# A change to a kernel

A Trainium2 kernel in raw Bass. Each change is traced through the code before it is run; then its result is given, and at the end why.

## The inputs

From the reference program:

~~~python
kernel_name = 'mk_gnn_resnorm_d4_gnn_r16_0c8bf1'
~~~

The reference program's inputs, by name, type and shape:

~~~text
x: float32 [6250, 256]
src: int32 [106250]
dst: int32 [106250]
edge_weight: float32 [106250]
L0_gnn_weight: float32 [256, 256]
L0_gnn_attn_l: float32 [4, 64]
L0_gnn_attn_r: float32 [4, 64]
L1_gnn_W: float32 [256, 256]
L2_gnn_W1: float32 [256, 256]
L2_gnn_b1: float32 [256]
L2_gnn_W2: float32 [256, 256]
L2_gnn_b2: float32 [256]
L3_gnn_W: float32 [256, 256]
~~~

## The kernel

This version passes the check below. Parts that the changes do not touch are left out, as marked.

~~~python
from contextlib import ExitStack
import concourse.bass as bass
from concourse import mybir
F32 = mybir.dt.float32
F32R = mybir.dt.float32r
BF16 = mybir.dt.bfloat16
I32 = mybir.dt.int32
U32 = mybir.dt.uint32
ALU = mybir.AluOpType
ACT = mybir.ActivationFunctionType
AX = mybir.AxisListType
N, D, E = 6250, 256, 106250
P = 128
NBK = 49
LAST = N - (NBK - 1) * P
EC = 831
ETAIL = E - (P - 1) * EC
NC = 18
# ... lines 19 to 21 left out
NPR = 25
NPOS = NPR + 1
# ... lines 24 to 26 left out
NDW = max(ND.values())
NBW = NBK - NDW
PITCH = 17
CB, NB = 2, 4
NBT = (NPOS + CB - 1) // CB
AHEAD, LEAD, SLACK = 6, 28, 24
EPS = 1e-5
NG, NM, NX = 7, 4, 4
# ... lines 35 to 38 left out
DB = 7
NDEG = (EC + 7) // 8
ROW_AT, WINDOW_AT, TURN_AT = 3, 8, (14, 15, 16)
DIGIT_AT = (22, 23, 24, 25, 26, 27, 28)
DEGREE_AT, ROOT_AT = 37, 44
# ... lines 44 to 50 stand in the diff
NHEAD = 2 * len(HEAD)
class Lane:
    def __init__(self, e):
        self.e, self.past = e, {}
    def wait_ge(self, sem, value):
        if value > self.past.get(sem, 0):
            self.past[sem] = value
            self.e.wait_ge(sem, value)
# ... lines 59 to 64 left out
def follow_first(groups, blocks_before):
    V_, S_, T_ = [], [], []
# ... lines 67 to 108 left out
def follow_late():
    V_, S_, T_ = [], [], []
# ... lines 111 to 166 left out
    done = [(NC * (b + 1), b) for b in range(chunks_of(p) // NC)]
    for i in range(NBK - chunks_of(p) // NC):
        done.append((min(k for k in range(chunks_of(p) + 1) if dense_of(p, k) >= NBK * (i + 1)), NB0[p] + i))
# ... lines 170 to 172 left out
def follow_pass(p):
    V_, S_, T_ = [], [], []
    for k, b in complete(p):
# ... lines 176 to 184 left out
        else:
# ... lines 186 to 189 left out
            S_.append((k, ("root", b)))
# ... lines 191 to 194 left out
            S_.append((k, ("normalize", b)))
            k += 1
        T_ += [(k, ("turn", b)), (k + 2, ("multiply", b))]
        S_ += [(k + 1, ("turned", b)), (k + 3, ("table", b))]
    return by_due(V_), by_due(S_), by_due(T_)
# ... lines 200 to 204 left out
def last_place(b, pair):
    return max(j for j in range(NPOS) if pair_at(b, j) == pair)
def build_order():
    dense = {(2 * d + 1) * NBK // (2 * NDW): NBW + d for d in range(NDW)}
    others = iter(range(NBW))
    return [dense[i] if i in dense else next(others) for i in range(NBK)]
BORDER = build_order()
def build_steps():
    V_, S_, T_ = [], [], []
# ... lines 214 to 222 stand in the diff
            T_.append((k + c * 14 // NC, ("permute", i, c)))
        S_.append((k + 15, ("cells", i)))
        k += 18
        for j in range(NPOS):
            at_ = k + j * PITCH // NPOS
            if j % CB == 0:
                V_.append((at_, ("pairhot", i, j // CB)))
                if b >= NBW:
                    S_.append((at_ + 1, ("third", i, j // CB)))
            T_.append((at_ + 1, ("pair", i, j)))
            pair = pair_at(b, j)
            whole = j == last_place(b, pair) and (pair % 2 == 1 or pair == NPR - 1)
            if whole:
                S_.append((at_ + 2, ("keep", i, pair // 2)))
            if b >= NBW:
                T_.append((at_ + 2, ("weigh", i, j)))
                if whole:
                    S_.append((at_ + 3, ("keepw", i, pair // 2)))
    V_.append((PITCH * NBK + NC, ("bad",)))
    return by_due(V_), by_due(S_), by_due(T_)
BUILD = build_steps()
def head_steps():
    V_, S_, T_ = [], [], []
# ... lines 246 to 260 left out
        for d, step in BUILD[engine]:
            out[d].append(step)
    if p == 3:
        for k, step in HEAD_STEPS[engine]:
# ... lines 265 to 283 left out
def general(nc, ctx, a, out, XS, TAB, settled):
    sb = lambda n, s, d=F32: ctx.enter_context(nc.sbuf_tensor(n, s, d))
# ... lines 286 to 303 left out
    GP = [ctx.enter_context(nc.psum_tensor(f"GP{i}", [P, 512], F32)) for i in range(8)]
# ... lines 305 to 309 left out
    pe0, n_ = {}, 2
# ... lines 311 to 315 left out
    at = {}
    part = lambda j: GP[j // 2][:, (j % 2) * D:(j % 2 + 1) * D]
    scale = {1: gd[0], 2: gd[1], 3: gd[1], 4: gd[2]}
    def vector(e):
        n = [0]
        def done(ins, name=None):
            ins.then_inc(s_gv, 1)
            n[0] += 1
            if name is not None:
                at[name] = n[0]
# ... lines 326 to 347 left out
        def sums(item, key, idx, weighted, take):
            for g, blocks in enumerate(groups):
                step(e.tensor_scalar, gkg[:, :], key[:, :], float(-g * GB * P), None, ALU.add, name=(item, g))
                base, p0 = n[0], pe0[item] + g * (EC + 1) + 1
                with e.Fori(0, EC) as i:
# ... lines 353 to 356 left out
                    e.wait_ge(s_gv, i * 4 + (base + 3))
                    if weighted:
                        e.tensor_scalar(gM[:, :], giota[:, :], gkc[:, 0:1], gR[:, 1:2], ALU.is_equal, ALU.mult).then_inc(s_gv, 1)
                    else:
                        e.tensor_scalar(gM[:, :], giota[:, :], gkc[:, 0:1], None, ALU.is_equal).then_inc(s_gv, 1)
# ... lines 362 to 430 left out
    def tensor(e):
# ... lines 432 to 441 left out
        def sums(item, rows, width):
            for g, blocks in enumerate(groups):
                base = at[item, g]
                e.wait_ge(s_gv, base)
                for i in range(7):
                    ins = e.matmul(GP[i][:, :], gz[:, 0:P], gz[:, :], start=True, stop=True)
                ins.then_inc(s_gp, 1)
                with e.Fori(0, EC) as i:
                    e.wait_ge(s_gv, i * 4 + (base + 4))
                    if item[0] == "sum":
                        e.wait_ge(s_gg[item[1]], i * 16 + 16 * (g * EC + 1))
                    for j in range(len(blocks)):
                        ins = e.matmul(part(j)[:, 0:width], gM[:, j * P:(j + 1) * P], rows[:, 0:width], start=False, stop=True,
                                       skip_group_check=True)
                    ins.then_inc(s_gp, 1)
# ... lines 457 to 472 left out
    def gpsimd(e):
        e.wait_ge(s_gv, at["begin"])
        e.iota(giota[:, :], [[1, GB * P]], base=0, channel_multiplier=0, allow_small_or_imprecise_dtypes=True).then_inc(s_gi, 1)
        e.iota(gpid[:, :], [[1, 1]], base=0, channel_multiplier=1, allow_small_or_imprecise_dtypes=True).then_inc(s_gi, 1)
        e.memset(gone[:, :], 1.0).then_inc(s_gq, 1)
        for q in (1, 2, 3, 4):
            e.wait_ge(s_gs, 16 * NBK * q)
            e.wait_ge(s_gz, 16 * 4)
            for g in range(len(groups)):
                base = at[("sum", q), g]
                with e.Fori(0, EC) as i:
                    e.wait_ge(s_gv, i * 4 + (base + 3))
# ... lines 485 to 492 left out
        for t_, n_ in ((gki[0], "dst"), (gki[1], "src"), (gw, "edge_weight")):
# ... lines 494 to 497 left out
        for t_, n_ in zip(gW, ("L1_gnn_W", "L2_gnn_W1", "L2_gnn_W2", "L3_gnn_W")):
            dma(t_[:, :, :], a[n_].rearrange("(t p) d -> p t d", p=P), s_gd)
        for t_, n_ in zip(gb, ("L2_gnn_b1", "L2_gnn_b2")):
# ... lines 501 to 512 left out
def program(nc, a, out):
# ... lines 514 to 519 left out
    with ExitStack() as ctx:
        flag = ctx.enter_context(nc.sbuf_tensor("flag", [1, 1], I32))
        named = {}
        def sem(n):
            if n not in named:
                named[n] = ctx.enter_context(nc.semaphore(n))
            return named[n]
# ... lines 527 to 529 left out
        sb = tiles(whole)
        X = sb("X", [P, NBK, D])
# ... lines 532 to 535 left out
        d1, d2, d3 = (sb(f"d{i}", [P, NBK]) for i in range(3))
        rstd = rq[4]
        bank = [whole.enter_context(nc.psum_tensor(f"PS{i}", [P, 512], F32)) for i in range(8)]
        PA, PT, PH, PR, PC = bank[0:2], bank[2], bank[3], bank[4], bank[5]
        PB = [bank[6], bank[7]]
        half = lambda t_, i: t_[:, (i % 2) * D:(i % 2 + 1) * D]
# ... lines 542 to 544 left out
        sb = tiles(last)
        HH = sb("HH", [P, 2, NBK, D], F32R)
# ... lines 547 to 550 left out
        sb = tiles(passes)
        H = sb("H", [P, NBK, D])
        rows4 = ExitStack()
        sb = tiles(rows4)
# ... lines 555 to 557 left out
        sb = tiles(early)
        win = sb("win", [P, 3, HC * P], I32)
        fst, rowi = sb("fst", [P, 2], I32), sb("rowi", [P, 1], U32)
        fstf, row98, o98, part, thr = (sb(n_, [P, 1]) for n_ in ("fstf", "row98", "o98", "part", "thr"))
        irep16 = sb("irep16", [P, 16, 6], BF16)
        dhb = [sb(f"dhb{i}", [P, 3 * DB, 16, 6], BF16) for i in range(2)]
        dha = [sb(f"dha{i}", [P, 3 * DB, 8, 6], BF16) for i in range(2)]
        adig, bdig = sb("adig", [P, NBK, NC], BF16), sb("bdig", [P, NBK, NC], BF16)
        ti = sb("ti", [P, NBK, NC], I32)
        pick8 = sb("pick8", [P, 8, P])
        mask6 = sb("mask6", [P, 8, 6])
        m6 = sb("m6", [P, DB, 48])
        dsum = sb("dsum", [P, NBK, 8])
        W1 = sb("Wt0", [P, 2, D])
        al, alb = sb("al", [P, NBK, 4]), sb("alb", [P, NBK, 4])
        amx, asum = sb("amx", [P, NBK]), sb("asum", [P, NBK])
        srcN, dstN = sb("srcN", [P, NBK], U32), sb("dstN", [P, NBK], U32)
        cnt = sb("cnt", [P, 2 * NBK])
        off98, pi = sb("off98", [P, 1]), [sb(f"pi{i}", [P, 1], I32) for i in range(3)]
        st98, sti = sb("st98", [P, 1]), sb("sti", [P, 1], U32)
        degI, dkI = sb("degI", [P, NBK]), sb("dkI", [P, NBK])
        keyi = sb("keyi", [P, EC], I32)
        early.close()
        late = ExitStack()
        sb = tiles(late)
        keyS = sb("keyS", [P, EC], I32)
        tS = [sb(f"tS{i}", [P, EC], I32) for i in range(2)]
        hi, lof = sb("hi", [P, EC], BF16), sb("lof", [P, EC], BF16)
        irep2, irep49 = sb("irep2", [P, P, 2], BF16), sb("irep49", [P, NBK, 8], BF16)
# ... lines 587 to 597 stand in the diff
        atp = [sb(f"atp{i}", [P, 512], BF16) for i in range(4)]
        wdoh = [sb(f"wdoh{i}", [P, 3, P, CB], BF16) for i in range(NB)]
        awp = [sb(f"awp{i}", [P, 512]) for i in range(3)]
        atf = [sb(f"atf{i}", [P, 512]) for i in range(2)]
        fill = sb("fill", [P, FILL_B])
        pay2 = sb("pay2", [P, NBK, 2, NC], BF16)
        pieces = ExitStack()
        sb = tiles(pieces)
        aw = [sb(f"aw{i}", [P, 7, P]) for i in range(NAW)]
        pieces.close()
        sb = tiles(passes)
        slots = sb("slots", [P, NBK, NC])
        clb = [sb(f"clb{i}", [P, 5, NPOS], BF16) for i in range(2)]
        clf = [sb(f"clf{i}", [P, NPOS]) for i in range(2)]
        clw = [sb(f"clw{i}", [P, NPOS]) for i in range(2)]
        payw = sb("payw", [P, NDW, 3, NC], BF16)
# ... lines 614 to 619 stand in the diff
        onehots = ExitStack()
        M = [tiles(onehots)(f"M{i}", [P, P]) for i in range(NM)]
        onehots.close()
        Mr = [sb(f"Mr{i}", [P, P], F32R) for i in range(NM)]
# ... lines 624 to 636 left out
        R = [sb(f"R{i}", [P, 2 * D], F32R) for i in range(NR - 1)]
        turned2 = ExitStack()
        xT += [tiles(turned2)(f"xT{i}", [P, 2, P]) for i in range(NX // 2, NX)]
        turned2.close()
        R.append(sb(f"R{NR - 1}", [P, 2 * D], F32R))
        tot, bad, ok = sb("tot", [P, 1]), sb("bad", [P, 1]), sb("ok", [P, 2])
        rt = [sb(f"rt{i}", [P, NBK]) for i in range(4)]
# ... lines 644 to 649 stand in the diff
        KW = win[0:2 * NBK, 2, :].bitcast(F32)
        s_v = sem("s_v")
        at = {}
        s_io, s_tr, s_xt, s_pj, s_ev = sem("s_io"), sem("s_tr"), sem("s_xt"), sem("s_pj"), sem("s_ev")
        s_mm, s_nt, s_st, s_wn, s_tot = sem("s_mm"), sem("s_nt"), sem("s_st"), sem("s_wn"), sem("s_tot")
# ... lines 655 to 660 stand in the diff
        s_el, s_e4 = [sem(f"s_el{i}") for i in range(4)], sem("s_e4")
        s_la = [sem(f"s_la{i}") for i in range(NAW)]
        s_t3, s_h3 = [sem(f"s_t3{i}") for i in range(2)], [sem(f"s_h3{i}") for i in range(8)]
        s_dgs, s_sq3, s_bad, s_w4, s_wt = sem("s_dgs"), sem("s_sq3"), sem("s_bad"), sem("s_w4"), sem("s_wt")
        s_cv, s_ca, s_p4, s_ld = sem("s_cv"), sem("s_ca"), sem("s_p4"), [sem(f"s_ld{i}") for i in range(3)]
        s_tb = [None] + [sem(f"s_tb{i}") for i in range(1, 4)]
        s_g = [sem(f"s_g{i}") for i in range(NG)]
        s_xs, s_out = sem("s_xs"), sem("s_out")
        L = {n: sem(f"l_{n}") for n in ("w0", "dst0", "dst1", "row", "atl", "atr", "sN", "sNt", "dN", "dNt", "src", "win",
                                        "W1", "W2", "W3", "W4", "b1", "b2")}
        l_x = [sem(f"l_x{i}") for i in range(9)]
# ... lines 672 to 716 left out
        def built(w):
# ... lines 718 to 723 left out
            w.wait_ge(s_pc, NPOS * NBK)
            w.wait_ge(s_wg, NPOS * NDW)
# ... lines 726 to 746 left out
        SET = [[PR, PC, PB[0], PB[1]], [PA[0], PA[1], PT, PH]]
        def vector(e):
            w = Lane(e)
            n = [0]
            def done(ins, name=None):
                ins.then_inc(s_v, 1)
                n[0] += 1
                if name is not None:
                    at[name] = n[0]
                return n[0]
            def after(*names):
                for name in names:
                    w.wait_ge(s_v, at[name])
# ... lines 760 to 774 left out
            w.wait_ge(s_io, 2)
# ... lines 776 to 785 left out
            done(e.tensor_copy(srcN[:, :], PA[0][:, 64:64 + NBK]), "srcN")
            done(e.tensor_scalar(off98[:, :], pid[:, :], float(NBK) - 0.5, float(HC * P), ALU.is_ge, ALU.mult), "off98")
            w.wait_ge(s_io, 4)
# ... lines 789 to 796 left out
            done(e.scalar_tensor_tensor(out=thr[:, :], in0=pid[:, :], scalar=float(P), in1=thr[:, :], op0=ALU.mult, op1=ALU.add), "thr")
# ... lines 798 to 806 left out
            for t in range(2):
                for col, vec in ((256, atr), (260, atl)):
# ... lines 809 to 811 left out
                    done(e.tensor_reduce(W0[:, t, col:col + 4], heads(wtmp[:, :]), AX.X, ALU.add), "wa")
# ... lines 813 to 816 left out
            done(e.tensor_scalar(pi[2][:, :], pi[1][:, :], 8, None, ALU.logical_shift_right), "pi2")
# ... lines 818 to 821 left out
            for i in range(8):
                if i:
                    w.wait_ge(s_v, n[0])
                    done(e.tensor_scalar(rt[0][:, i:i + 1], rt[0][:, i - 1:i], 16.0, None, ALU.add))
                w.wait_ge(s_v, n[0])
# ... lines 827 to 832 stand in the diff
            after("keyf", "thr")
            done(e.tensor_scalar(junk[0:98, :], keyf[0:98, :], thr[0:98, 0:1], 0.0, ALU.is_lt, ALU.add, accum_out=part[0:98, :]), "part")
            after("part")
            done(e.tensor_scalar(st98[0:98, :], part[0:98, :], o98[0:98, 0:1], float(E - SPAN), ALU.add, ALU.min), "st98")
            after("st98", "off98")
            done(e.tensor_tensor(sti[0:98, :], st98[0:98, :], off98[0:98, :], ALU.add), "sti")
            def soft(g, i):
# ... lines 840 to 842 left out
                bc = lambda t_: t_[:, s7].unsqueeze(2).to_broadcast([P, n7, 4])
# ... lines 844 to 848 left out
                elif i == 1:
                    done(e.tensor_reduce(amx[:, s7], A_, AX.X, ALU.max), ("soft", g, 1))
                elif i == 2:
                    done(e.tensor_tensor(B_, A_, bc(amx), ALU.subtract), ("soft", g, 2))
                elif i == 3:
                    w.wait_ge(s_ex, g + 1)
                    done(e.tensor_reduce(asum[:, s7], A_, AX.X, ALU.add), ("soft", g, 3))
# ... lines 856 to 933 left out
            done(e.scalar_tensor_tensor(out=flat(cell), in0=vm, scalar=-64.0, in1=t0, op0=ALU.mult, op1=ALU.add), "cell")
# ... lines 935 to 938 left out
            done(e.tensor_scalar(pay2[:, :, 1, :], dlo[:, :, :], 1.0, None, ALU.add), "pay1")
# ... lines 940 to 990 left out
            done(e.tensor_tensor(d1[:, :], d1[:, :], dkI[:, :], ALU.mult), "d1")
# ... lines 992 to 1057 left out
            def onehot(p, k):
# ... lines 1059 to 1061 left out
                if p == 1:
                    ins = e.tensor_scalar(M[m % NM][:, :], iot[:, :], dlo[:, b, c:c + 1], None, ALU.is_equal)
                else:
                    ins = e.tensor_scalar(Mr[m % NM][:, :], iot[:, :], dlo[:, b, c:c + 1], None, ALU.is_equal)
                done(ins, ("M", m))
                if p > 1:
                    slot, _ = gather_of(pass_gather(p, k))
                    both = R[m % NR]
                    w.wait_ge(s_rw, m - NK + 1)
                    done(e.scalar_tensor_tensor(out=both[:, D:2 * D], in0=G[slot][:, 0:D], scalar=wD[:, b, c:c + 1],
                                                in1=both[:, 0:D].bitcast(F32), op0=ALU.mult, op1=ALU.subtract), ("low", m))
            def degrees(i):
# ... lines 1074 to 1076 left out
                w.wait_ge(s_dgs, i - 1)
                for q in range(0, g, 2):
                    g2 = min(2, g - q)
                    done(e.tensor_tensor(column_pair(B, q)[:, :, 0:g2], irep2[:, :, 0:g2],
# ... lines 1081 to 1086 stand in the diff
                if kind == "low":
                    low(i)
                    return
                b = BORDER[i] if kind not in ("deg", "dinv") else i
                own, j = b // 2, i % 2
                if kind == "pieces":
                    done(e.tensor_copy(payw[:, :, 0, :], wD[:, NBW:NBK, :]), "piece0")
                    after("piece0")
                    done(e.tensor_tensor(wrest[:, :, :], wD[:, NBW:NBK, :], payw[:, :, 0, :], ALU.subtract), "rest0")
                    after("rest0")
                    done(e.tensor_copy(payw[:, :, 1, :], wrest[:, :, :]), "piece1")
                    after("piece1")
                    done(e.tensor_tensor(wrest[:, :, :], wrest[:, :, :], payw[:, :, 1, :], ALU.subtract), "rest1")
                    after("rest1")
                    done(e.tensor_copy(payw[:, :, 2, :], wrest[:, :, :]), "piece2")
# ... lines 1102 to 1149 stand in the diff
                    w.wait_ge(s_pm, NC * (i - 1) + c + 1)
                    done(e.tensor_scalar(S[:, c, :], iob[:, 0:P], slots[:, b, c:c + 1], None, ALU.is_equal), ("place", i, c))
                elif kind == "pairhot":
                    n_ = NBT * i + step[2]
                    j0 = CB * step[2]
                    g = min(CB, NPOS - j0)
                    value = lambda q, m_: clb[j][:, q, j0:j0 + g].unsqueeze(1).to_broadcast([P, m_, g])
                    w.wait_ge(s_ce, i + 1)
                    if n_ >= NB:
                        before = n_ - NB
                        w.wait_ge(s_pc, batch_end(before))
                        if BORDER[before // NBT] >= NBW:
                            w.wait_ge(s_wg, batch_end(before) - NPOS * (before // NBT - weighed_before(before // NBT)))
                    done(e.tensor_tensor(doh[n_ % NB][:, :, 0:g], irepD[:, :, 0:g], value(1, P), ALU.is_equal), ("doh", n_))
                    for q in range(g):
                        done(e.tensor_scalar(soh[n_ % NB][:, q, :], iob[:, :], clf[j][:, j0 + q:j0 + q + 1], None, ALU.is_equal),
                             ("pairhot", n_))
                    if b >= NBW:
                        after(("doh", n_))
                        done(e.tensor_tensor(wdoh[n_ % NB][:, 0:2, :, 0:g], doh[n_ % NB][:, :, 0:g].unsqueeze(1).to_broadcast([P, 2, P, g]),
                                             clb[j][:, 2:4, j0:j0 + g].unsqueeze(2).to_broadcast([P, 2, P, g]), ALU.mult), ("weighted", n_))
                elif kind == "bad":
                    after(("place", NBK - 1, NC - 1))
                    done(e.tensor_scalar(slots[:, :, :], slots[:, :, :], 127.5, 0.0, ALU.is_ge, ALU.add, accum_out=bad[:, :]), "bad")
# ... lines 1174 to 1186 left out
                elif kind == "deg":
                    if b == 0:
                        w.wait_ge(s_io, 9)
# ... lines 1190 to 1207 left out
            def low(q):
                b = HEAD_BLOCKS[q]
                w.wait_ge(s_hi, q + 1)
                e.tensor_tensor(HH[:, 1, b, :], H4[:, b, :], HH[:, 0, b, :].bitcast(F32), ALU.subtract).then_inc(s_lo, 1)
# ... lines 1212 to 1272 left out
        def scalar(e):
# ... lines 1274 to 1283 left out
            def turned(i):
# ... lines 1285 to 1287 left out
                e.copy(xT_of(i)[:, :, :].rearrange("p t n -> p (t n)"), turns(i)[:, 0:D]).then_inc(s_xt, 1)
            def rows(b):
                w.wait_ge(s_pj, b + 1)
                e.copy(H[:, b, :], PB[b % 2][:, 0:D])
                e.copy(alb[:, b, :], PB[b % 2][:, D:D + 4]).then_inc(s_ev, 1)
            def table(p, b):
                i = PLACE[p - 1][b]
                w.wait_ge(s_pj, project_at(p, i) + 1)
                if p == 1:
                    w.wait_ge(s_v, max(at["d1"], at["mix", b]))
# ... lines 1298 to 1310 left out
            def normalize(p, b, name):
                w.wait_ge(s_v, at["nmr", p, name])
                e.activation(X[:, b, :], X[:, b, :], ACT.Identity, bias=nmr[:, b:b + 1], scale=rstd[:, b, 0:1]).then_inc(s_nm, 1)
# ... lines 1314 to 1359 left out
            e.copy(W4[:, 0, 0:D], PT[:, 0:D])
            e.copy(W4[:, 1, 0:D], PA[1][:, 0:D]).then_inc(s_w4, 1)
            def weight_column(k):
# ... lines 1363 to 1365 left out
                e.copy(G[slot][:, D:D + 1], wD[:, k // NC, k % NC:k % NC + 1]).then_inc(s_wc, 1)
            def weighted_rows(p, k):
# ... lines 1368 to 1373 left out
                e.activation(R[m % NR][:, 0:D], G[slot][:, 0:D], ACT.Copy, scale=wD[:, k // NC, k % NC:k % NC + 1]).then_inc(s_rw, 1)
            def high(q):
                b = HEAD_BLOCKS[q]
                w.wait_ge(s_dn, DN0[4])
                w.wait_ge(s_v, at["own", 3, b])
                w.wait_ge(s_ev, project_of(4, b) + 1)
                e.copy(HH[:, 0, b, :], H4[:, b, :]).then_inc(s_hi, 1)
# ... lines 1381 to 1386 stand in the diff
                    w.wait_ge(s_pm, NC * (i + 1))
                    if i >= 2:
                        n_ = NBT * (i - 1) - 1
                        w.wait_ge(s_v, max(at["pairhot", n_], at.get(("weighted", n_), 0)))
                    e.copy(clf[i % 2][:, :], PC[:, 0:NPOS])
                    if q_ == 5:
                        e.copy(clw[i % 2][:, :], PC[:, 4 * NPOS:5 * NPOS])
                    e.copy(clb[i % 2][:, 0:q_, :].rearrange("p k t -> p (k t)"), PC[:, 0:q_ * NPOS]).then_inc(s_ce, 1)
                elif step[0] == "third":
# ... lines 1396 to 1399 left out
                    for q in range(min(CB, NPOS - j0)):
                        ins = e.activation(wdoh[n_ % NB][:, 2, :, q], doh[n_ % NB][:, :, q], ACT.Copy, scale=clw[i % 2][:, j0 + q:j0 + q + 1])
                    ins.then_inc(s_tw, 1)
                elif step[0] == "keep":
                    i, m_ = step[1], step[2]
                    n_ = i * (NSG - 1) + m_ - 1
                    wid = 512 if m_ < NSG - 1 else D
                    w.wait_ge(s_pc, i * NPOS + last_place(BORDER[i], min(2 * m_ + 1, NPR - 1)) + 1)
                    if m_ == 0:
                        w.wait_ge(s_af[i % 2], 16 * (i // 2))
                        e.copy(atf[i % 2][:, :], fill_bank(*step)[:, :]).then_inc(s_ar, 1)
                    else:
                        w.wait_ge(s_ap[n_ % 4], 16 * (n_ // 4))
                        e.copy(atp[n_ % 4][:, 0:wid], fill_bank(*step)[:, 0:wid]).then_inc(s_ar, 1)
                elif step[0] == "keepw":
                    i, m_ = step[1], step[2]
                    n_ = weighed_before(i) * NSG + m_
                    wid = 512 if m_ < NSG - 1 else D
                    w.wait_ge(s_wg, weighed_before(i) * NPOS + last_place(BORDER[i], min(2 * m_ + 1, NPR - 1)) + 1)
                    w.wait_ge(s_wp[n_ % 3], 16 * (n_ // 3))
                    e.copy(awp[n_ % 3][:, 0:wid], fill_bank(*step)[:, 0:wid]).then_inc(s_kw, 1)
# ... lines 1421 to 1449 left out
            def cast(j):
# ... lines 1451 to 1453 left out
                e.copy(cr[(j + 1) % 2][:, :, 0:wide(g)], br[j % 3][:, :, 0:wide(g)]).then_inc(s_ca, 1)
# ... lines 1455 to 1473 left out
        def tensor(e):
# ... lines 1475 to 1504 left out
            def windows(q):
# ... lines 1506 to 1511 left out
                for i, c in enumerate(range(5) if q % 2 == 0 else range(5, HC)):
                    ins = e.transpose((PH, PR)[q % 2][:, i * 98:(i + 1) * 98], src_[:, c * P:(c + 1) * P], ident[0:98, 0:98])
                ins.then_inc(s_wn, 1)
            def digits(r):
# ... lines 1516 to 1518 left out
                for b in range(DB):
                    for i in range(3):
                        q = 3 * b + i
                        ins = e.matmul((PC, PR)[r % 2][0:96, b * 48:(b + 1) * 48], dhb[r % 2][:, q, :, :].rearrange("p t i -> p (t i)"),
                                       dha[r % 2][:, q, :, :].rearrange("p t i -> p (t i)"), start=i == 0, stop=i == 2)
                ins.then_inc(s_dg, 1)
# ... lines 1525 to 1529 left out
            for b in range(NBK):
# ... lines 1531 to 1536 left out
                if b == DEGREE_AT:
                    w.wait_ge(s_v, max(at["dsum"], at["pick8"], at["mask6"]))
                    for i in range(8):
                        ins = e.matmul(PC[:, 0:NBK], pick8[0:96, i, :], dsum[0:96, :, i], start=i == 0, stop=i == 7)
                    ins.then_inc(s_ds, 1)
                    w.wait_ge(s_v, at["tot"])
                    e.matmul(PR[:, 0:1], ones[:, :], tot[:, :], start=True, stop=True).then_inc(s_tot, 1)
# ... lines 1544 to 1551 left out
            def follow(p, step):
                kind, b = step
                if kind == "turn":
# ... lines 1555 to 1558 left out
                    turn(turn_of(p + 1, b), hb[PLACE[2][b] % 3] if p == 2 else X[:, b, :])
# ... lines 1560 to 1569 left out
            for i in range(2):
                for j in range(2):
                    ins = e.transpose((PT, PA[1])[i][:, j * P:(j + 1) * P], W4r[:, j, i * P:(i + 1) * P], ident[:, :])
            ins.then_inc(s_wt, 1)
            def behind_(step):
# ... lines 1575 to 1577 left out
                    degrees(i)
                    return
                if kind == "head":
                    head(i)
# ... lines 1582 to 1606 stand in the diff
                    ps = half(fill_bank("keep", i, pair // 2), pair)
                    w.wait_ge(s_v, at["pairhot", n_])
                    fill_free(w, "keep", i, pair // 2)
                    d_, s_ = doh[n_ % NB][:, :, q], soh[n_ % NB][:, q, :]
                    if j == own:
                        e.matmul(ps, d_, s_, start=True, stop=False)
                        ins = e.matmul(ps[:, (b % 2) * P:(b % 2 + 1) * P], identb[:, :], identb[:, :], start=False, stop=False)
                    else:
                        ins = e.matmul(ps, d_, s_, start=j != own + 1, stop=True)
                    ins.then_inc(s_pc, 1)
                elif kind == "weigh":
# ... lines 1618 to 1623 left out
                    for h in range(2):
                        for t in range(3):
                            ins = e.matmul(ps[:, h * P:(h + 1) * P], soh[n_ % NB][:, q, h * P:(h + 1) * P], wdoh[n_ % NB][:, t, :, q],
                                           start=j != own + 1 and h == 0 and t == 0, stop=t == 2, skip_group_check=True)
                    ins.then_inc(s_wg, 1)
                elif kind == "bad":
                    w.wait_ge(s_v, at["bad"])
                    w.wait_ge(s_ce, NBK)
                    e.matmul(PC[:, 0:1], ones[:, :], bad[:, :], start=True, stop=True).then_inc(s_bad, 1)
            def degrees(n_):
# ... lines 1634 to 1639 left out
                for i in range(g):
                    ins = e.matmul(PR[:, 0:NBK], column_pair(B, i)[:, :, i % 2], oh[:, :, i], start=c0 + i == 0, stop=c0 + i == EC - 1)
                ins.then_inc(s_dgs, 1)
            def unit(p, u):
# ... lines 1644 to 1657 left out
                ins = e.matmul(ps, aw[n_ % NAW][:, s_ % 7, :], H[:, s_, :], start=s_ == 0, stop=s_ == NBK - 1)
                if s_ % 7 == 6:
                    ins.then_inc(s_dn, 1)
            def head(n):
                i, part = HEAD[n // 2], HEAD_PARTS[n % 2]
# ... lines 1663 to 1666 left out
                w.wait_ge(s_lo, n // 2 * PB_ + part[-1] + 1)
                for bb in part:
                    for s in range(4):
                        ins = e.matmul(SET[0][s][:, :], cr[counts][:, bb, s * P:(s + 1) * P], HH[:, :, i * PB_ + bb, :],
                                       start=n == 0 and bb == 0, stop=n == NHEAD - 1 and bb == PB_ - 1)
                ins.then_inc(s_e4, 1)
            def aggregate(p):
                other = behind(p, 2)
                end = chunks_of(p)
                for k in range(end):
# ... lines 1677 to 1696 left out
                    else:
                        e.matmul(ps, Mr[m % NM][:, :], R[m % NR][:, :], start=c == 0, stop=c == NC - 1).then_inc(s_mm, 1)
# ... lines 1699 to 1714 left out
            def piece(j):
# ... lines 1716 to 1719 left out
                for bb in range(PB_):
                    b = i * PB_ + bb
                    for s in blocks_of(g):
                        ins = e.matmul(SET[g % 2][s % 4][:, :], cr[(j + 1) % 2][:, bb, (s % 4) * P:(s % 4 + 1) * P], HH[:, :, b, :],
                                       start=b == 0, stop=b == NBK - 1)
                ins.then_inc(s_p4, 1)
# ... lines 1726 to 1735 left out
        def gpsimd(e):
            w = Lane(e)
            io = lambda t_, pat, base=0, cm=0: e.iota(t_, pat, base=base, channel_multiplier=cm,
                                                      allow_small_or_imprecise_dtypes=True).then_inc(s_io, 1)
            io(iot[:, :], [[1, P]])
# ... lines 1741 to 1746 stand in the diff
                if i >= NG:
                    slot_free(w, i)
                ids = (dstN, srcN)[i % 2]
                e.indirect_dma_start(G[slot][:, 0:D], None, a["x"],
                                     bass.IndirectOffsetOnAxis(ap=ids[:, i // 2:i // 2 + 1], axis=0)).then_inc(s_g[slot], 16)
            for b in range(NBK):
# ... lines 1753 to 1756 left out
                if b == WINDOW_AT:
                    w.wait_ge(s_v, at["sti"])
                    for t_, n_ in ((KD, "dst"), (KS, "src"), (KW, "edge_weight")):
                        e.indirect_dma_start(t_, None, a[n_].rearrange("(n o) -> n o", o=1),
                                             bass.IndirectOffsetOnAxis(ap=sti[0:98, 0:1], axis=0)).then_inc(L["win"], 16)
# ... lines 1762 to 1768 stand in the diff
                w.wait_ge(s_v, at["nmr", 0, GROUPS[GROUP_OF[b]]])
                e.tensor_scalar(X[:, b, :], X[:, b, :], rstd[:, b, 0:1], nmr[:, b:b + 1], ALU.mult, ALU.add).then_inc(s_ng, 1)
            def aggregate(p):
# ... lines 1772 to 1776 left out
                for k in range(chunks_of(p)):
# ... lines 1778 to 1781 left out
                    if p == 2 and k == 8:
                        w.wait_ge(s_v, at["pad"])
                        io(irep2[:, :, :], [[1, P], [0, 2]])
                        io(irep49[:, :, :], [[1, NBK], [0, 8]])
# ... lines 1786 to 1790 left out
        def sync(e):
# ... lines 1792 to 1811 left out
            def keep(kind, i, m_):
                b = BORDER[i]
                wid = 512 if m_ < NSG - 1 else D
                w.wait_ge(*kept(kind, i, m_))
# ... lines 1816 to 1824 left out
            def load(p, n_):
# ... lines 1826 to 1851 left out
            def reload(r):
                w.wait_ge(s_dn, (ND[2] - 1) * 7 + min(r, 6) + 1)
                w.wait_ge(s_v, max(at["own", 2, b] for b in (range(7 * r, min(7 * r + 7, NBK - 1)) if r < 7 else [NBK - 1])))
# ... lines 1855 to 1877 left out
            def load_head(n):
                b0, part = HEAD[n // 2] * PB_, HEAD_PARTS[n % 2]
# ... lines 1880 to 1936 left out
~~~

## The check

Each version is built for the chip and then run in the instruction-level simulator with its race detector on. The run must end, and the outputs must be finite and agree with the reference within bounds. A version can fail by a data race, a semaphore race, a deadlock, NaN or inf, wrong values, a read of memory that it has not written, or a refusal by the build. The simulator fills memory that was never written with NaN and refuses most reads of bytes that still belong to an earlier tile.

## Change 1, to the kernel above

~~~diff
--- before.py
+++ after.py
@@ -44,7 +44,9 @@
 EARLY_AT = ((7, 14, 18), (24, 36, 39), (37, 43, 46), (45, 48, 48))
 NSG, PB_ = 13, 7
 NAW, NR = 4, 3
-FILL_B, FILL_C = 1208, 290
+FILL_B, FILL_C = 866, 10
+TW = 4
+TG = [range(c, min(c + TW, NC)) for c in range(0, NC, TW)]
 HEAD = (0, 1, 2, 5, 6, 3, 4)
 HEAD_BLOCKS = [PB_ * i + j for i in HEAD for j in range(PB_)]
 HEAD_PARTS = [range(0, 4), range(4, PB_)]
@@ -214,9 +216,11 @@
     V_.append((3, ("pieces",)))
     for i, b in enumerate(BORDER):
         k = PITCH * i
+        S_.append((max(k - 2, 0), ("dup", i)))
         V_ += [(k, ("cellhot", i)), (k + 7, ("pick", i)), (k + 8, ("pack", i)), (k + 9, ("over", i)), (k + 10, ("less", i)),
                (k + 11, ("slots", i)), (k + PITCH - 1, ("load", i))]
-        T_ += [(k + 1 + j, ("rank", i, j)) for j in range(3)]
+        T_ += [(k + 1, ("totals", i)), (k + 4, ("rank", i))]
+        S_.append((k + 2, ("totals", i)))
         k += PITCH
         for c in range(NC):
             V_.append((k - 1 + c * 14 // NC, ("place", i, c)))
@@ -587,11 +591,13 @@
         big = [sb(f"big{i}", [P, 8 * (P + NBK)], BF16) for i in range(2)]
         late.close()
         sb = tiles(passes)
-        irep25 = sb("irep25", [P, NPR, NC], BF16)
+        celltab = sb("celltab", [P, NPR, NPOS], BF16)
         iob, irepD = sb("iob", [P, D], BF16), sb("irepD", [P, P, CB], BF16)
-        OH = [sb(f"OH{i}", [P, NPOS, NC], BF16) for i in range(2)]
-        OHP = sb("OHP", [P, 5, NPOS, NC], BF16)
-        sel, slot0 = sb("sel", [P, NPOS, NC]), sb("slot0", [P, NC])
+        OH = [sb(f"OH{i}", [P, NC, NPOS], BF16) for i in range(2)]
+        OHP = sb("OHP", [P, NC, 5, NPOS], BF16)
+        sel, slot0 = sb("sel", [P, NC, NPOS]), sb("slot0", [P, NC])
+        celld = [sb(f"celld{i}", [P, NC, 2], BF16) for i in range(2)]
+        payd = [sb(f"payd{i}", [P, NC, 5, 2], BF16) for i in range(2)]
         S = sb("S", [P, NC, P], BF16)
         soh = [sb(f"soh{i}", [P, CB, D], BF16) for i in range(NB)]
         doh = [sb(f"doh{i}", [P, P, CB], BF16) for i in range(NB)]
@@ -614,6 +620,8 @@
         wrest = sb("wrest", [P, NDW, NC])
         cell = sb("cell", [P, NBK, NC], BF16)
         lowerb, onesb, identb = (sb(n_, [P, P], BF16) for n_ in ("lowerb", "onesb", "identb"))
+        prefix = sb("prefix", [P, NC * NPOS], BF16)
+        counted = [sb(f"counted{i}", [P, len(TG)], BF16) for i in range(2)]
         fill2 = sb("fill2", [P, FILL_C])
         W2 = sb("Wt1", [P, 2, D])
         G = [sb(f"G{i}", [P, D + 1]) for i in range(NG)]
@@ -644,6 +652,8 @@
         rs = rt
         degS = sb("degS", [P, NBK])
         nodes = win[:, 2, 0:2 * P].rearrange("p (i n) -> p i n", i=2)
+        apart = ti[:, 0:NPOS, :].rearrange("p b c -> p (b c)")
+        turns_ = dhb[0][:, :, :, :].rearrange("p g t i -> p (g t i)").bitcast(I32)[:, 0:NPOS * NC]
         junk = win[:, 0, 0:EC].bitcast(BF16)[:, 0:EC]
         heads = lambda t_: t_.rearrange("p (h d) -> p h d", h=4)
         KD, KS = (win[0:2 * NBK, i, :] for i in range(2))
@@ -655,6 +665,7 @@
         s_rw, s_ng, s_tw = sem("s_rw"), sem("s_ng"), sem("s_tw")
         s_dg, s_ds, s_sqd, s_ex, s_sq, s_nm, s_hid = (sem(n_) for n_ in ("s_dg", "s_ds", "s_sqd", "s_ex", "s_sq", "s_nm", "s_hid"))
         s_rk, s_pm, s_ce, s_pc, s_ar = sem("s_rk"), sem("s_pm"), sem("s_ce"), sem("s_pc"), sem("s_ar")
+        s_tc, s_te, s_ct, s_du = (sem(n_) for n_ in ("s_tc", "s_te", "s_ct", "s_du"))
         s_wg, s_kw, s_wc, s_dn, s_lo, s_hi = (sem(n_) for n_ in ("s_wg", "s_kw", "s_wc", "s_dn", "s_lo", "s_hi"))
         s_ap, s_wp = [sem(f"s_ap{i}") for i in range(4)], [sem(f"s_wp{i}") for i in range(3)]
         s_af = [sem(f"s_af{i}") for i in range(2)]
@@ -827,6 +838,16 @@
                 done(e.tensor_scalar(pick8[:, i, :], iot[:, :], rt[0][:, i:i + 1], None, ALU.is_equal), "pick8")
             done(e.tensor_scalar(mask6[:, :, :], iot[:, 0:6].unsqueeze(1).to_broadcast([P, 8, 6]), rt[1][:, 0:1], None,
                                  ALU.is_equal), "mask6")
+            w.wait_ge(s_io, 5)
+            after("thr")
+            done(e.tensor_scalar(turns_, apart, 2521, None, ALU.mult), "pr0")
+            after("pr0")
+            done(e.tensor_scalar(turns_, turns_, 16, None, ALU.logical_shift_right), "pr1")
+            after("pr1")
+            done(e.scalar_tensor_tensor(out=prefix[:, :], in0=turns_, scalar=float(NPOS), in1=apart, op0=ALU.mult, op1=ALU.is_equal), "pr2")
+            after("pr2")
+            done(e.scalar_tensor_tensor(out=prefix[:, :], in0=apart, scalar=float(TW * NPOS), in1=prefix[:, :], op0=ALU.is_gt, op1=ALU.mult),
+                 "prefix")
             w.wait_ge(L["row"], 16)
             keyf = keyi[:, :].bitcast(F32)
             done(e.tensor_copy(keyf[0:98, :], keyi[0:98, :]), "keyf")
@@ -1081,6 +1102,7 @@
                                          lof[:, c0 + q:c0 + q + g2].unsqueeze(1).to_broadcast([P, P, g2]), ALU.is_equal))
                 done(e.tensor_tensor(oh, irep49[:, :, 0:g], hi[:, c0:c0 + g].unsqueeze(1).to_broadcast([P, NBK, g]),
                                      ALU.is_equal), ("degS", i))
+            twos = lambda t_: t_.rearrange("p c (t v) -> p c t v", v=2)
             def behind_(step):
                 kind = step[0]
                 i = step[1] if len(step) > 1 else 0
@@ -1102,48 +1124,44 @@
                 elif kind == "cellhot":
                     O_ = OH[j]
                     if i == 0:
+                        w.wait_ge(s_ct, NPR + 2)
                         w.wait_ge(s_io, 7)
                         w.wait_ge(s_ev, project_of(1, NBK - 1) + 1)
-                        after("cell", "pay1", "dsum", "d1")
+                        after("dsum", "d1")
                     if i >= 2:
                         w.wait_ge(s_rk, i - 1)
                         after(("load", i - 2))
-                    done(e.memset(O_[:, own + 1, :], 0.0))
-                    if own + 2 < NPOS:
-                        done(e.tensor_tensor(O_[:, own + 2:NPOS, :], irep25[:, own + 1:NPR, :],
-                                             cell[:, b, :].unsqueeze(1).to_broadcast([P, NPR - own - 1, NC]), ALU.is_equal))
-                    done(e.tensor_tensor(O_[:, 0:own + 1, :], irep25[:, 0:own + 1, :],
-                                         cell[:, b, :].unsqueeze(1).to_broadcast([P, own + 1, NC]), ALU.is_equal), ("cellhot", i))
+                    w.wait_ge(s_du, i + 1)
+                    done(e.tensor_tensor(twos(O_[:, :, :]), twos(celltab[:, own, :].unsqueeze(1).to_broadcast([P, NC, NPOS])),
+                                         celld[j][:, :, :].unsqueeze(2).to_broadcast([P, NC, NPOS // 2, 2]), ALU.is_equal), ("cellhot", i))
                 elif kind == "pick":
                     w.wait_ge(s_rk, i + 1)
                     if i:
                         after(("pack", i - 1))
-                    done(e.tensor_tensor(sel[:, :, :], PR[:, 0:NPOS * NC].rearrange("p (t c) -> p t c", c=NC), OH[j][:, :, :],
+                    done(e.tensor_tensor(sel[:, :, :], PR[:, 0:NPOS * NC].rearrange("p (c t) -> p c t", t=NPOS), OH[j][:, :, :],
                                          ALU.mult), ("pick", i))
                 elif kind == "pack":
                     after(("pick", i))
                     if i:
                         after(("slots", i - 1))
-                    done(e.tensor_reduce(slot0[:, :], sel[:, :, :].rearrange("p t c -> p c t"), AX.X, ALU.add), ("pack", i))
+                    done(e.tensor_reduce(slot0[:, :], sel[:, :, :], AX.X, ALU.add), ("pack", i))
                 elif kind == "over":
                     after(("pack", i))
-                    done(e.scalar_tensor_tensor(out=OH[j][:, own + 1, :], in0=slot0[:, :], scalar=127.5, in1=OH[j][:, own, :],
+                    done(e.scalar_tensor_tensor(out=OH[j][:, :, own + 1], in0=slot0[:, :], scalar=127.5, in1=OH[j][:, :, own],
                                                 op0=ALU.is_ge, op1=ALU.mult), ("over", i))
                 elif kind == "less":
                     after(("over", i))
-                    done(e.tensor_tensor(OH[j][:, own, :], OH[j][:, own, :], OH[j][:, own + 1, :], ALU.subtract), ("less", i))
+                    done(e.tensor_tensor(OH[j][:, :, own], OH[j][:, :, own], OH[j][:, :, own + 1], ALU.subtract), ("less", i))
                 elif kind == "slots":
-                    done(e.scalar_tensor_tensor(out=slots[:, b, :], in0=OH[j][:, own + 1, :], scalar=-128.0, in1=slot0[:, :],
+                    done(e.scalar_tensor_tensor(out=slots[:, b, :], in0=OH[j][:, :, own + 1], scalar=-128.0, in1=slot0[:, :],
                                                 op0=ALU.mult, op1=ALU.add), ("slots", i))
                 elif kind == "load":
                     after(("less", i))
                     w.wait_ge(s_pm, NC * i)
-                    spread_ = lambda t_, n_: (t_.unsqueeze(2).to_broadcast([P, n_, NPOS, NC]),
-                                              OH[j][:, :, :].unsqueeze(1).to_broadcast([P, n_, NPOS, NC]))
-                    if b >= NBW:
-                        after("piece2")
-                        done(e.tensor_tensor(OHP[:, 2:5, :, :], *spread_(payw[:, b - NBW, :, :], 3), ALU.mult))
-                    done(e.tensor_tensor(OHP[:, 0:2, :, :], *spread_(pay2[:, b, :, :], 2), ALU.mult), ("load", i))
+                    q_ = 5 if b >= NBW else 2
+                    for q in range(q_):
+                        done(e.tensor_tensor(twos(OHP[:, :, q, :]), payd[j][:, :, q, :].unsqueeze(2).to_broadcast([P, NC, NPOS // 2, 2]),
+                                             twos(OH[j][:, :, :]), ALU.mult), ("load", i))
                 elif kind == "place":
                     c = step[2]
                     after(("slots", i))
@@ -1381,6 +1399,20 @@
             def behind_(step):
                 if step[0] == "high":
                     high(step[1])
+                elif step[0] == "dup":
+                    i, b = step[1], BORDER[step[1]]
+                    w.wait_ge(s_v, max(at["load", i - 2] if i >= 2 else 0, at["cell"], at["pay1"], at["piece2"] if b >= NBW else 0))
+                    e.copy(celld[i % 2][:, :, :], cell[:, b, :].unsqueeze(2).to_broadcast([P, NC, 2]))
+                    if b >= NBW:
+                        e.copy(payd[i % 2][:, :, 2:5, :], payw[:, b - NBW, :, :].rearrange("p q c -> p c q").unsqueeze(3).to_broadcast([P, NC, 3, 2]))
+                    e.copy(payd[i % 2][:, :, 0:2, :], pay2[:, b, :, :].rearrange("p q c -> p c q").unsqueeze(3).to_broadcast([P, NC, 2, 2])).then_inc(s_du, 1)
+                elif step[0] == "totals":
+                    i = step[1]
+                    w.wait_ge(s_tc, i + 1)
+                    w.wait_ge(s_rk, i - 1)
+                    e.copy(counted[i % 2][0:TW * NPOS, 0:len(TG) - 1], PR[0:TW * NPOS, NPOS * NC:NPOS * NC + len(TG) - 1])
+                    m_ = len(TG[-1]) * NPOS
+                    e.copy(counted[i % 2][0:m_, len(TG) - 1:len(TG)], PR[0:m_, NPOS * NC + len(TG) - 1:NPOS * NC + len(TG)]).then_inc(s_te, 1)
                 elif step[0] == "cells":
                     i = step[1]
                     q_ = 5 if BORDER[i] >= NBW else 2
@@ -1582,25 +1614,32 @@
                     return
                 b = BORDER[i]
                 own = b // 2
-                if kind == "rank":
-                    O_, part = OH[i % 2], step[2]
+                if kind == "totals":
+                    O_ = OH[i % 2]
                     w.wait_ge(s_v, at["cellhot", i])
                     if i:
                         w.wait_ge(s_v, at["pick", i - 1])
-                    R = PR[:, 0:NPOS * NC].rearrange("p (t c) -> p t c", c=NC)
-                    if part == 0:
-                        e.matmul(PR[:, 0:NPOS * NC], lowerb[:, :], O_[:, :, :], start=True, stop=False)
-                    for c in range(6 * part, min(6 * part + 6, NC - 1)):
-                        ins = e.matmul(R[:, :, c + 1:NC], onesb[:, :], O_[:, :, c:c + 1].to_broadcast([P, NPOS, NC - 1 - c]),
-                                       start=False, stop=c == NC - 2)
-                    if part == 2:
-                        ins.then_inc(s_rk, 1)
+                    for t, g in enumerate(TG):
+                        m_ = len(g) * NPOS
+                        ins = e.matmul(PR[0:m_, NPOS * NC + t:NPOS * NC + t + 1], O_[:, g[0]:g[-1] + 1, :].rearrange("p c t -> p (c t)"),
+                                       onesb[:, 0:1], start=True, stop=True)
+                    ins.then_inc(s_tc, 1)
+                elif kind == "rank":
+                    O_ = OH[i % 2]
+                    w.wait_ge(s_v, at["prefix"])
+                    w.wait_ge(s_te, i + 1)
+                    e.matmul(PR[:, 0:NPOS * NC], lowerb[:, :], O_[:, :, :], start=True, stop=False)
+                    for t, g in enumerate(TG):
+                        m_, n_ = len(g) * NPOS, (NC - g[0]) * NPOS
+                        ins = e.matmul(PR[:, (g[0] + 1) * NPOS:NC * NPOS], counted[i % 2][0:m_, t:t + 1].to_broadcast([m_, P]),
+                                       prefix[0:m_, NPOS:n_], start=False, stop=t == len(TG) - 1)
+                    ins.then_inc(s_rk, 1)
                 elif kind == "permute":
                     c = step[2]
                     q_ = 5 if b >= NBW else 2
                     w.wait_ge(s_v, max(at["place", i, c], at["load", i]))
                     w.wait_ge(s_ce, i)
-                    e.matmul(PC[:, 0:q_ * NPOS], S[:, c, :], OHP[:, 0:q_, :, c], start=c == 0, stop=c == NC - 1).then_inc(s_pm, 1)
+                    e.matmul(PC[:, 0:q_ * NPOS], S[:, c, :], OHP[:, c, 0:q_, :], start=c == 0, stop=c == NC - 1).then_inc(s_pm, 1)
                 elif kind == "pair":
                     j = step[2]
                     pair, n_, q = pair_at(b, j), NBT * i + j // CB, j % CB
@@ -1741,6 +1780,7 @@
             io(pid[:, :], [[1, 1]], cm=1)
             io(base128[:, :], [[P, NBK]])
             io(irep16[:, :, :], [[1, 16], [0, 6]])
+            io(apart, [[1, NC * NPOS]], base=TW * NPOS, cm=-1)
             w.wait_ge(s_v, at["srcN"])
             def rows(i):
                 slot, _ = gather_of(i)
@@ -1762,7 +1802,13 @@
                 rows(2 * b)
                 rows(2 * b + 1)
             w.wait_ge(s_v, at["adig"])
-            io(irep25[:, :, :], [[1, NPR], [0, NC]], base=-64)
+            ct = lambda t_, pat, base: e.iota(t_, pat, base=base, channel_multiplier=0,
+                                              allow_small_or_imprecise_dtypes=True).then_inc(s_ct, 1)
+            ct(celltab[:, :, :], [[0, NPR], [1, NPOS]], -65)
+            w.wait_ge(s_ct, 1)
+            for o in range(NPR):
+                ct(celltab[:, o, 0:o + 1], [[1, o + 1]], -64)
+            ct(celltab[:, :, :].rearrange("p o t -> p (o t)")[:, 1:1 + (NPOS + 1) * (NPR - 1) + 1:NPOS + 1], [[0, NPR]], -100)
             io(iob[:, :], [[1, D]])
             io(irepD[:, :, :], [[1, P], [0, CB]], base=1)
             for b in SHARED:
~~~

### Trace

1. Hunks in order.
   - Constants: `FILL_B` 1208→866, `FILL_C` 290→10, `TW`=4, `TG`= groups starting at 0, 4, 8, 12, 16 (five, the last of width 2).
   - Schedule: scalar `dup` and `totals`; tensor `totals` and a single `rank`.
   - Tiles: `celltab` for `irep25`; OH, OHP and sel go c-major; `celld`, `payd`, `prefix`, `counted`; views `apart` (in ti) and `turns_` (in dhb[0]).
   - Semaphores: s_tc, s_te, s_ct, s_du.
   - Vector: prefix construction, cellhot through load. Scalar: dup, totals. Tensor: totals and rank in bank PR, new permute slice. Gpsimd: apart, celltab.

2. Iota counts. s_io was iot, pid, base128, irep16, irep25=5, iob=6, irepD=7. Now apart=5, iob=6, irepD=7. The waits for 7 and, after irep2 and irep49, for 9 keep their meaning. s_ct: 1+25+1=27=`NPR + 2`.

3. celltab. The first iota gives t-65 everywhere. Row o is rewritten for t≤o with t-64. The strided one starts at 1 with step 27 and has 25 elements: o*26+(o+1), value -100. Only the first overlaps the rest, and `w.wait_ge(s_ct, 1)` orders it. The old compare for t≥own+2 used irep25[t-1] = t-65, and t-64 at or below own; both match. A valid cell is some t0-64 with a small block index, so -100 stands in for the memset of zero. Values are exact in bf16.

4. prefix. apart = 104+f-p, from -23 to 571. For 26k, 65546k>>16 = k up to k=21. For 26k-1, the product is below 65536k because 10k<2521. Negatives shift to about 65535 and cannot match. So pr2 marks multiples of 26, and `is_gt` 104 demands f>p: same t, later column. Every product stays below 2^24. turns_ needs 468 words and dhb[0] holds 1008. Each dependent step has an `after`, and `part` waits on keyf, a later s_v count than prefix, before the windows can be fetched.

5. Rank, by hand. Group 0: 104 totals, output columns 26:468, prefix 26:468. Group 2: g[0]=8, output 234:468, prefix 26:260, both 234 wide. Group 4: g[0]=16, m_=52, output 442:468, prefix 26:52. A later chunk sees every earlier chunk's count once. Counts are at most 128, exact in bf16. The broadcast stationary operand has a step of 0, inside the fast-load range.

6. Does putting totals in the rank bank spoil accumulation? Columns 468:473 fit in 512. The Trainium skill's PSUM page says `first_mm` clears bits of the bank, not data. Totals need no later add, and rank's own start=True over 0:468 comes afterwards. The five groups each begin and end in one matmul, so none is open when the next clears.

7. Bank conflicts in PR. Tensor totals(i) waits pick(i-1); the scalar read waits `s_tc` i+1; rank waits `s_te` i+1; pick waits s_rk i+1. The accesses form a chain. counted[i%2] is refilled after s_rk≥i-1, meaning rank(i-2) is finished. The read ranges 0:104 by four columns and 0:52 by one were all written.

8. Operands. twos(OH) is 18×13×2; celld broadcasts as [2,18],[0,13],[1,2]: three free dims, as in the surviving weighted multiply. payd's q source has three free dims too. permute takes OHP[:, c, 0:q_, :], giving q-major PC columns as before. pick, pack, over, less and slots all follow the c-major layout; pack's reduce now runs over the innermost t.

9. Can `dup` deadlock against `pieces`? cellhot 0 is due at 0 and waits s_du 1; pieces is due at 3. If BORDER[0] were dense, dup 0 would wait piece2 behind cellhot 0. Position 0 is dense only if 49//(2*NDW)=0, that is NDW≥25. ND is in left-out lines, so this needs the space sums.

10. Offsets from the start of early, rounding tiles to 32 bytes. The FILL_B area: celltab +384, celld 192, payd 768, total 1344; fill 4832→3488, also 1344. Everything from pay2 (46624..50176) on is unmoved there. aw spans 50176..64512. After it: slots through clw reach 54816, then payw and wrest, cell 1792, three 256s, prefix 960, counted 64, fill2 64, W2 2048, then G. G must clear aw, since passes use both. That needs payw+wrest≥4000 now. With NDW=22 they take 2400+1600=4000, so G starts exactly at 64512. This fits a deliberate sizing at 22; the HEAD order, with blocks 21 to 34 last, also suggests fewer than 25 dense blocks. At 22 the first dense position is 1, whose dup is due at 15, after pieces. The deadlock question is answered by inference, not by a printed line.

11. Early overlap. prefix lies beyond 54816, while early ends at 49600, so its early write hits no early tile. It lies under aw, whose loads come after the build; the exact wait is left out. celld and payd sit at 10944..11904, inside win row 2, the KW window. Is KW still being read when dup 0 writes? Scalar has by then evacuated rows(48) after s_pj 49, and tensor work completes in order behind that. The window transposes are in the same block loop; their exact position is not printed. celltab reaches 1312 in win row 0, after adig, which is derived from that dst window.

12. Buffer reuse. dup(i) waits load(i-2), whose earlier cellhot used the same celld. cellhot waits s_du i+1, so load(i) may read payd; pay1, cell and piece2 moved into dup's wait. cellhot keeps dsum and d1. OHP is rewritten after s_pm NC*i. OH[j] waits s_rk i-1 and load(i-2).

13. Middle-trip order, i=10: dup 168, cellhot 170, tensor totals 171, scalar totals 172, rank 174, pick 177, load 186. load(8) is due at 152, before dup. Permutes of block 9 run at 170..183, before load(10). At i=48 the same holds, with no modulo trip.

14. Weighing. The arithmetic, layouts and handshakes agree. The leftover risks are NDW≥25, which would hang at cellhot 0, and an unseen wait on the relocated bytes. The riskiest new access is scalar's copy into counted out of the shared bank PR, closed by `w.wait_ge(s_te, i + 1)` before rank and `w.wait_ge(s_tc, i + 1)` before the copy. The forecast is a pass.

Verdict before the run: it passes the check (chance of passing: 77 in 100).

### Result

The version passed the check. It also gave the right result on a Trainium2 chip.

## Why change 1 passed

A near version read memory that it had not written, or went out of bounds:

~~~text
RuntimeError: Attempt to read data for sbuf tensor srcN (id: 55) accessed memory that's potentially conflicting with
  - pay2 (line 532, 
~~~

From that version to this one:

~~~diff
--- before.py
+++ after.py
@@ -569,5 +569,4 @@
         adig, bdig = sb("adig", [P, NBK, NC], BF16), sb("bdig", [P, NBK, NC], BF16)
         ti = sb("ti", [P, NBK, NC], I32)
-        tj = sb("tj", [P, 26, NC], I32)
         pick8 = sb("pick8", [P, 8, P])
         mask6 = sb("mask6", [P, 8, 6])
@@ -654,5 +653,6 @@
         degS = sb("degS", [P, NBK])
         nodes = win[:, 2, 0:2 * P].rearrange("p (i n) -> p i n", i=2)
-        apart, turns_ = (t_[:, 0:26, :].rearrange("p b c -> p (b c)") for t_ in (ti, tj))
+        apart = ti[:, 0:NPOS, :].rearrange("p b c -> p (b c)")
+        turns_ = dhb[0][:, :, :, :].rearrange("p g t i -> p (g t i)").bitcast(I32)[:, 0:NPOS * NC]
         junk = win[:, 0, 0:EC].bitcast(BF16)[:, 0:EC]
         heads = lambda t_: t_.rearrange("p (h d) -> p h d", h=4)
~~~

The tight place is SBUF layout. `prefix` needs a scratch view of `NPOS * NC` = 468 int32, 1872 bytes. The kept line is `turns_ = dhb[0][:, :, :, :]...bitcast(I32)[:, 0:NPOS * NC]`; `dhb[0]` holds 4032 bytes, so no early tile moves.

The near version instead allocated `tj` after `ti`. That pushes every later early tile up by 1888 padded bytes. Counting from the start of early with a nine-block `HC` (inferred, its line is left out), `srcN` goes from 44768..44992 to 46656..46880. `pay2`, allocated for the later pass work, starts at 46624. The message names exactly this pair: a read of `srcN` over `pay2`. The reader is likely the `rows` gather, whose `ids = (dstN, srcN)[i % 2]` is still used in the block loop, while "pay1" already writes `pay2`.

In the passing version `dstN` ends at 45216, below `pay2`, so both index tiles stay clear. `after("pr0")` through `after("pr2")` order the scratch use. The later first write of `dhb[0]` is in left-out lines.

The rule, that most reads may not touch bytes a later tile has taken over, comes from the check's statement and the message. The chip's behaviour for the near version was not run.

The trace in hindsight. The deciding steps were 4, which fitted `turns_` into `dhb[0]` (468 of 1008 words), and 10, which placed `pay2` at 46624..50176. Neither joined the two: no step asked whether `srcN` and `dstN`, read late by the gathers, stay below `pay2`. Step 11 checked only the new tiles.

Step 9's question rested on the left-out `ND`, step 10's 22 on inference, and step 11's offsets on the left-out `HC`. The result settles the hang doubt of step 9 and the relocated-bytes doubt of step 11 for this version, in the simulator and in the chip's right result. It does not prove 22.

To carry over. When scratch is added to a group of tiles whose space is reused by later tiles, recompute where every following tile lands and compare each one's last read with the first write of the tile now over it. Reusing an idle tile of the group avoids the shift.
